# A change to a kernel

A Trainium2 kernel in Tile for eight cores. Each change is traced through the code before it is run; then its result is given, and at the end why.

## The inputs

From the reference program:

~~~python
kernel_name = 'mk_decoder_preln_d1_seqx_r4_b7de1d'
~~~

The reference program's inputs, by name, type and shape, before any split over the cores:

~~~text
x: bfloat16 [2, 512, 1024]
ctx_4096: bfloat16 [2, 1024, 1024]
L0_attn_W_in: bfloat16 [4096, 1024]
L0_attn_conv_w: bfloat16 [2048, 4]
L0_attn_conv_b: bfloat16 [2048]
L0_attn_Wx: bfloat16 [96, 2048]
L0_attn_dt_ln_w: bfloat16 [64]
L0_attn_b_ln_w: bfloat16 [16]
L0_attn_c_ln_w: bfloat16 [16]
L0_attn_Wdt: bfloat16 [2048, 64]
L0_attn_dt_bias: bfloat16 [2048]
L0_attn_A: bfloat16 [2048, 16]
L0_attn_D_param: bfloat16 [2048]
L0_attn_W_out: bfloat16 [1024, 2048]
L0_xattn_x1_scale: bfloat16 [1]
L0_xattn_x1_zp: bfloat16 [1]
L0_xattn_x2_scale: bfloat16 [1]
L0_xattn_x2_zp: bfloat16 [1]
L0_ffn_w_gate: bfloat16 [2752, 1024]
L0_ffn_w_up: bfloat16 [2752, 1024]
L0_ffn_w_down: bfloat16 [1024, 2752]
~~~

## The kernel

This version passes the check below. Parts that the changes do not touch are left out, as marked.

~~~python
from contextlib import ExitStack
import concourse.bass as bass
import concourse.tile as tile
from concourse import mybir
BF = mybir.dt.bfloat16
F16 = mybir.dt.float16
F32 = mybir.dt.float32
U8 = mybir.dt.uint8
ALU = mybir.AluOpType
ACT = mybir.ActivationFunctionType
AX = mybir.AxisListType
ALL = [list(range(8))]
# ... lines 13 to 31 left out
def kernel(tc: tile.TileContext, ins: dict, outs: list) -> None:
    nc = tc.nc
    V, S, G, T = nc.vector, nc.scalar, nc.gpsimd, nc.tensor
    out = outs[0]
    pid = nc.partition_id()
    q = pid % 4
    b4 = (pid // 4) * 4
    es = ExitStack()
    P = es.enter_context(tc.sbuf_pool(name="P", bufs=1))
# ... lines 41 to 45 left out
    psT = es.enter_context(tc.psum_pool(name="psT", bufs=2))
    def bank():
        return psA.tile([128, 512], F32, name="bank")
    def ybank():
        return psY.tile([128, 512], F32, name="ybank")
    def tbank(dt=BF):
        return psT.tile([128, 1024], dt, name="tbank")
    def bcast(stream, dst, src, pattern="R p f -> S p R f", kind="repeat"):
        with tc.collective(replica_groups=ALL, shared_outs=[dst], sems=1, stream=stream) as cc:
            inc = cc.remote_dma_broadcast_einops(dst, src, remote_sem=cc.sems[0], **{kind: pattern})
            cc.wait_inc(cc.sems[0], inc, acquire=[dst])
    ident = P.tile([128, 128], BF, name="ident")
    ident16 = P.tile([128, 128], F16, name="ident16")
    ones = P.tile([128, 128], BF, name="ones")
    mhalf = P.tile([128, 8], F32, name="mhalf")
    nmagic = P.tile([128, 1], F32, name="nmagic")
    qs_b = P.tile([128, 4], BF, name="qs_b")
    qs = P.tile([128, 4], F32, name="qs")
    qinv = P.tile([128, 4], F32, name="qinv")
    nzp = P.tile([128, 2], F32, name="nzp")
    s12 = P.tile([128, 1], F32, name="s12")
    s11 = P.tile([128, 1], F32, name="s11")
    A_sb = P.tile([128, 4, 16], F32, name="A_sb")
    vecs = P.tile([128, 12], F32, name="vecs")
    diagD = P.tile([128, 4, 128], BF, name="diagD")
    wdtT = P.tile([64, 4, 128], BF, name="wdtT")
    dtT = P.tile([64, 512], BF, name="dtT")
    bcn = P.tile([128, 4, 32], BF, name="bcn")
    CT = P.tile([16, 512], BF, name="CT")
    u = P.tile([128, 4, 512], BF, name="u")
# ... lines 76 to 83 stand in the diff
    for y in ys:
        V.memset(y[:], 0.0)
    V.memset(nmagic[:], -MAGIC)
    G.affine_select(out=ident[:], in_=ones[:], compare_op=ALU.is_equal, fill=0.0, base=0,
                    pattern=[[-1, 128]], channel_multiplier=1)
    S.preload_act_table_set("silu_and_others")
# ... lines 90 to 120 stand in the diff
    def load_ctx(k):
        nc.sync.dma_start(out=craw[k][:], in_=ctx[0, k * 128:(k + 1) * 128, :])
    def load_gu(raw, nm):
        nc.sync.dma_start(out=raw[:, 0:2, :], in_=ins[nm][0:256, :].rearrange("(i p) k -> p i k", p=128))
        nc.sync.dma_start(out=raw[0:88, 2, :], in_=ins[nm][256:344, :])
    cw_b = R.tile([128, 4, 4], BF, name="cw_b")
    vec_b = R.tile([12, 128], BF, name="vec_b")
    wx_b = R.tile([96, 512], BF, name="wx_b")
    wdt_b = R.tile([128, 4, 64], BF, name="wdt_b")
# ... lines 130 to 138 stand in the diff
    nc.gpsimd.dma_start(out=vec_b[4:8, :], in_=ins["L0_attn_dt_bias"].ap().rearrange("(c p) -> c p", p=128))
    nc.gpsimd.dma_start(out=vec_b[8:12, :], in_=ins["L0_attn_D_param"].ap().rearrange("(c p) -> c p", p=128))
    for i, nm in enumerate(("x1_scale", "x1_zp", "x2_scale", "x2_zp")):
        nc.sync.dma_start(out=qs_b[:, i:i + 1], in_=ins["L0_xattn_" + nm][:].partition_broadcast(128))
# ... lines 143 to 163 stand in the diff
            V.tensor_scalar(ve[:], mv[:, 1:2], 1e-5, None, op0=ALU.add)
        else:
            V.tensor_scalar(ve[:], mv[:, 1:2], 1e-5, s2, op0=ALU.add, op1=ALU.mult)
        rs = pool.tile([128, 1], F32, name="rs" + tag)
        G.tensor_tensor(rs[:], ve[:], mhalf[:, 0:1], op=ALU.pow)
        return rs
# ... lines 170 to 192 stand in the diff
            pin[c] = bank()
        for k in range(8):
            T.matmul(pin[c][:, hf * 256:(hf + 1) * 256], wT[c][:, k, :], xT[:, k, hf * 256:(hf + 1) * 256],
                     start=(k == 0), stop=(k == 7))
    def evac_up(c):
# ... lines 198 to 263 stand in the diff
    def scale_fin(am, n, w, tag):
        if n > 1:
            V.tensor_reduce(am[0:w, n:n + 1], am[0:w, 0:n], axis=AX.X, op=ALU.max)
        a = am[0:w, n:n + 1] if n > 1 else am[0:w, 0:1]
        sw = RW.tile([128, 1], F32, name="sw" + tag)
        V.tensor_scalar(sw[0:w, :], a, 1.0 / 127.0, 1e-8, op0=ALU.mult, op1=ALU.max)
        iw = RW.tile([128, 1], F32, name="iw" + tag)
        V.reciprocal(iw[0:w, :], sw[0:w, :])
# ... lines 272 to 360 stand in the diff
    gate_silu(1, pg1)
    ms = R2.tile([128, 12], F32, name="ms")
    V.tensor_reduce(ms[:, 0:4], sq[:, :, 0:64], axis=AX.X, op=ALU.add)
    V.tensor_scalar(ms[:, 0:4], ms[:, 0:4], 1.0 / 64, 1e-6, op0=ALU.mult, op1=ALU.add)
    rss = R2.tile([128, 12], F32, name="rss")
    G.tensor_tensor(rss[:, 0:4], ms[:, 0:4], mhalf[:, 0:4], op=ALU.pow)
    V.tensor_reduce(ms[:, 4:12].rearrange("p (j h) -> p j h", j=4),
# ... lines 368 to 406 stand in the diff
                    bcw[:].rearrange("p (h n) -> p h n", h=2).unsqueeze(1).to_broadcast([128, 4, 2, 16]), op=ALU.mult)
    V.tensor_tensor(bcn[:], pss3[:, :, 64:96], sc[:].rearrange("p j h n -> p j (h n)"), op=ALU.mult)
    ptc = tbank()
    for j in range(4):
        T.transpose(ptc[0:16, j * 128:(j + 1) * 128], bcn[:, j, 16:32], ident[:])
    for n0, n1 in ((1, 2), (2, 4), (4, 8), (8, 12), (12, 16)):
        for j in range(4):
            G.affine_select(out=dB[:, j, n0:n1, :],
# ... lines 415 to 432 stand in the diff
            T.matmul(py[c][:], diagD[:, c, :], u[:, c, :], start=True, stop=False)
        pb = bank()
        for j in range(4):
# ... lines 436 to 508 stand in the diff
        O = O_es.enter_context(tc.sbuf_pool(name="O", bufs=1, side="right", reuse_waits="tile"))
# ... lines 510 to 520 stand in the diff
            po.append(bank())
        for hf in range(2):
            T.matmul(po[hf][:], ident[:], xo[:, hf * 512:(hf + 1) * 512], start=True, stop=False)
    def out_proj(c):
        for hf in range(2):
            for s in range(4):
                m = T.matmul(po[hf][:].rearrange("p (r o) -> p r o", r=4),
# ... lines 528 to 590 stand in the diff
            nk = min(8, nblk - k0)
            pt = tbank(dt)
            for k in range(nk):
                T.transpose(pt[:, k * 128:(k + 1) * 128], src[:, (k0 + k) * 128:(k0 + k + 1) * 128], idt[:])
# ... lines 595 to 600 stand in the diff
        V.bn_stats(st[:, hf, :], po[hf][:])
    mv = Q.tile([128, 2], F32, name="mv2")
    V.bn_aggr(mv[:], st[:])
    rs = pow_rs(mv, Q, "2", s11[:])
    nb2 = Q.tile([128, 2], F32, name="nb2")
    V.tensor_scalar(nb2[:, 1:2], mv[:, 0:1], -1.0, None, op0=ALU.mult)
    V.tensor_scalar(nb2[:, 0:1], nb2[:, 1:2], rs[:], qs[:, 1:2], op0=ALU.mult, op1=ALU.add)
    xq8 = Q.tile([128, 1024], U8, name="xq8")
    xq = Q.tile([128, 1024], BF, name="xq", tag="xi")
    V.tensor_scalar(xq8[:, 0:512], po[0][:], rs[:], nb2[:, 0:1], op0=ALU.mult, op1=ALU.add)
    S.activation(xq8[:, 512:1024], po[1][:], ACT.Identity, bias=nb2[:, 0:1], scale=rs[:])
    V.tensor_scalar(xq[:, 0:512], xq8[:, 0:512], qs[:, 1:2], None, op0=ALU.subtract)
    S.activation(xq[:, 512:1024], xq8[:, 512:1024], ACT.Identity, bias=nzp[:, 0:1])
    for hf in range(2):
        S.copy(x1[:, hf * 512:(hf + 1) * 512], po[hf][:])
    xqT = Q.tile([128, 1024], BF, name="xqT", tag="xT")
    def evac_plain(dst):
        def f(eng, o, src, w):
            (V.tensor_copy if eng is V else S.copy)(dst[:, o:o + w], src)
        return f
    def evac_magic(dst):
        def f(eng, o, src, w):
            if eng is V:
                V.tensor_scalar(dst[:, o:o + w], src, MAGIC, None, op0=ALU.subtract)
            else:
                S.activation(dst[:, o:o + w], src, ACT.Identity, bias=nmagic[:])
        return f
    transpose_rows(xq, 8, BF, ident, evac_plain(xqT))
    xx = Q.tile([128, 1032], F32, name="x2")
    halves = (xx[:, 0:512], xx[:, 516:1028])
    mm = Q.tile([128, 4], F32, name="mm")
    st = Q.tile([128, 2, 6], F32, name="st3")
    for hf in range(2):
        ps = bank()
        for k in range(8):
            m = T.matmul(ps[:], xqT[:, k * 128:(k + 1) * 128], ctxq[:, k, hf * 512:(hf + 1) * 512], start=(k == 0), stop=(k == 7))
        xh = halves[hf]
        V.scalar_tensor_tensor(xh, ps[:], s12[:], x1[:, hf * 512:(hf + 1) * 512], op0=ALU.mult, op1=ALU.add)
        V.bn_stats(st[:, hf, :], xh)
# ... lines 640 to 647 stand in the diff
    c3 = Q.tile([128, 4], F32, name="c3")
    V.tensor_reduce(mm[:, 0:1], xx[:, 516:1029], axis=AX.X, op=ALU.max)
    V.tensor_reduce(mm[:, 1:2], xx[:, 515:1028], axis=AX.X, op=ALU.min)
# ... lines 651 to 660 stand in the diff
        ix = Q.tile([128, 1], F32, name="ix" + tag)
        V.reciprocal(ix[:], sx[:])
        return sx, ix
    V.tensor_tensor(mm[:, 2:3], mv[:, 0:1], mm[:, 1:2], op=ALU.subtract)
    V.scalar_tensor_tensor(mm[:, 3:4], mm[:, 0:1], mv[:, 0:1], mm[:, 2:3], op0=ALU.subtract, op1=ALU.max)
    sx = Q.tile([128, 1], F32, name="sx3")
    V.tensor_scalar(sx[:], mm[:, 3:4], c3[:, 1:2], 1e-8, op0=ALU.mult, op1=ALU.max)
    ix = Q.tile([128, 1], F32, name="ix3")
    V.reciprocal(ix[:], sx[:])
    a3 = Q.tile([128, 2], F32, name="a3")
    V.tensor_tensor(a3[:, 0:1], rs[:], ix[:], op=ALU.mult)
    V.tensor_scalar(a3[:, 1:2], c3[:, 0:1], a3[:, 0:1], MAGIC, op0=ALU.mult, op1=ALU.add)
    x16 = Q.tile([128, 1024], F16, name="x16")
    V.tensor_scalar(x16[:, 0:512], halves[0], a3[:, 0:1], a3[:, 1:2], op0=ALU.mult, op1=ALU.add)
# ... lines 675 to 681 stand in the diff
        pg = bank()
        for k in range(8):
            T.matmul(pg[:, 0:344], xiT[:, k * 128:(k + 1) * 128], wg[:, r, k * 344:(k + 1) * 344], start=(k == 0), stop=(k == 7))
        sgm = Q.tile([128, 344], F32, name="sgm", bufs=2)
        S.activation(sgm[:], pg[:, 0:344], ACT.Silu, scale=sx[:])
        for a, b in (((0, 256), (256, 344)) if r == 7 else ((0, 344),)):
            pu = bank()
            for k in range(8):
                m = T.matmul(pu[:, a:b], xiT[:, k * 128:(k + 1) * 128], wu[:, r, k * 344 + a:k * 344 + b],
                             start=(k == 0), stop=(k == 7))
            hv = h[:, r * 344 + a:r * 344 + b]
# ... lines 693 to 709 stand in the diff
    with tc.collective(replica_groups=ALL, shared_outs=[og[:, f, :, :] for f in range(4)], sems=4, stream="out") as cc:
        for f in range(4):
            ps = bank()
            for k in range(22):
                T.matmul(ps[:, 0:256].rearrange("p (r o) -> p r o", r=2), hT[:, k * 128:(k + 1) * 128],
                         wd[:, 2 * f:2 * f + 2, k * 128:(k + 1) * 128], start=(k == 0), stop=(k == 21))
            cs = slice(f * 256, (f + 1) * 256)
            V.scalar_tensor_tensor(o[:, cs], ps[:, 0:256], sh[:], halves[f // 2][:, f % 2 * 256:f % 2 * 256 + 256],
                                   op0=ALU.mult, op1=ALU.add)
            inc = cc.remote_dma_broadcast_einops(og[:, f, :, :], o[:, cs], remote_sem=cc.sems[f], repeat="R p f -> S p R f")
            cc.wait_inc(cc.sems[f], inc, acquire=[og[:, f, :, :]])
            (nc.sync if f % 2 else nc.scalar).dma_start(out=of[:, :, cs], in_=og[:, f, :, :])
    es.close()
~~~

## The check

Each version is built for the chip and then run in the instruction-level simulator with its race detector on. The run must end, and the outputs must be finite and agree with the reference within bounds. A version can fail by a data race, a semaphore race, a deadlock, NaN or inf, wrong values, a read of memory that it has not written, or a refusal by the build. The simulator fills memory that was never written with NaN and refuses most reads of bytes that still belong to an earlier tile. Tile gives a tile its slot at its first write; tiles of one tag take their slots in the order in which the code first writes them, while other ready work may be reordered; a deadlock over slots is found when the kernel is built.

## Change 1, to the kernel above

~~~diff
--- before.py
+++ after.py
@@ -76,8 +76,10 @@
     gate = P.tile([128, 4, 512], BF, name="gate")
     xo = P.tile([128, 1024], BF, name="xo")
     yrecv = [P.tile([128, 8, 128], BF, name=f"yrecv{c}") for c in range(4)]
-    wg = P.tile([128, 8, 8 * 344], BF, name="wg")
     ys = [P.tile([128, 2, 512], BF, name=f"ys{i}") for i in range(2)]
+    snds = {}
+    def new_snd(tag):
+        snds[tag] = P.tile([128, 2816], BF, name="snd_" + tag, tag="snd", bufs=2)
     ctxq = XP.tile([128, 8, 1024], BF, name="ctxq")
     V.memset(ones[:], 1.0)
     V.memset(mhalf[:], -0.5)
@@ -90,31 +92,33 @@
     PE_E, ACT_E, DVE_E, POOL_E, SP_E = (mybir.EngineType.PE, mybir.EngineType.Activation, mybir.EngineType.DVE,
                                         mybir.EngineType.Pool, mybir.EngineType.SP)
     def keep_warm(n):
-        ps = ybank()
+        ps = bank()
         for _ in range(n):
             m = T.matmul(ps[:].rearrange("p (a t) -> p a t", a=4), ones[:], ones[:].unsqueeze(1).to_broadcast([128, 4, 128]), start=True, stop=True)
         return m
     RW_es, P2_es = ExitStack(), ExitStack()
-    RW = RW_es.enter_context(tc.sbuf_pool(name="RW", bufs=1))
+    RW = RW_es.enter_context(tc.sbuf_pool(name="RW", bufs=1, side="right"))
+    raw_g = RW.tile([128, 3, 1024], BF, name="raw_g", tag="gd", bufs=1)
     raw_u = RW.tile([128, 3, 1024], BF, name="raw_u")
-    raw_d = RW.tile([128, 2752], BF, name="raw_d")
     R2 = P2_es.enter_context(tc.sbuf_pool(name="PRE2", bufs=1, side="right"))
     xT = R2.tile([128, 8, 512], BF, name="xT")
     wTg = R2.tile([128, 4, 8, 128], BF, name="wTg")
     raw_o = R2.tile([128, 2048], BF, name="raw_o")
+    craw67 = [R2.tile([128, 1024], BF, name=f"craw{k}") for k in (6, 7)]
     R = PRE_es.enter_context(tc.sbuf_pool(name="PRE", bufs=1))
     x_sb = R.tile([128, 4, 1024], BF, name="x_sb")
-    xns = [R.tile([128, 1024], BF, name=f"xn{i}") for i in range(2)]
-    dconv = R.tile([128, 2, 4, 128], BF, name="dconv")
+    xns = [R.tile([128, 1024], BF, name=f"xn{i}") for i in range(4)]
+    dconv = R.tile([128, 3, 4, 128], BF, name="dconv")
     up = [R.tile([128, 516], BF, name=f"up{c}") for c in range(4)]
-    wi = [R.tile([128, 1024], BF, name=f"wi{c}", tag="wi", bufs=4) for c in range(8)]
+    wi = [R.tile([128, 1024], BF, name=f"wi{c}") for c in range(8)]
     wT = [R.tile([128, 8, 128], BF, name=f"wT{c}") for c in range(4)]
-    raw_g = R.tile([128, 3, 1024], BF, name="raw_g")
-    craw = [R.tile([128, 1024], BF, name=f"craw{k}", tag="craw", bufs=4) for k in range(8)]
-    acc = [R.tile([128, 512], F32, name=f"acc{c}") for c in range(2)]
+    craw = [R.tile([128, 1024], BF, name=f"craw{k}") for k in range(6)] + craw67
+    acc = R.tile([128, 512], F32, name="acc")
     ms_all = tc.manual_schedule(engines={PE_E, ACT_E, DVE_E, POOL_E, SP_E})
     ms_all.__enter__()
     x, W_in, ctx = ins["x"], ins["L0_attn_W_in"], ins["ctx_4096"]
+    def load_x(j):
+        nc.sync.dma_start(out=x_sb[:, j, :], in_=x[0, j * 128:(j + 1) * 128, :])
     def load_wi(c):
         row = (c // 4) * 2048 + (c % 4) * 128
         nc.sync.dma_start(out=wi[c][:], in_=W_in[bass.ds(q * 512 + row, 128), :])
@@ -130,9 +134,11 @@
     A_b = R.tile([128, 4, 16], BF, name="A_b")
     bcw_b = R.tile([128, 32], BF, name="bcw_b")
     dtw_b = R.tile([64, 1], BF, name="dtw_b")
-    for j in range(4):
-        nc.sync.dma_start(out=x_sb[:, j, :], in_=x[0, j * 128:(j + 1) * 128, :])
-    for c in range(4):
+    for j in range(3):
+        load_x(j)
+    load_wi(0)
+    load_x(3)
+    for c in range(1, 4):
         load_wi(c)
     nc.gpsimd.dma_start(out=cw_b[:], in_=ins["L0_attn_conv_w"].ap().rearrange("(c p) k -> p c k", p=128))
     nc.gpsimd.dma_start(out=vec_b[0:4, :], in_=ins["L0_attn_conv_b"].ap().rearrange("(c p) -> c p", p=128))
@@ -143,21 +149,19 @@
     nc.sync.dma_start(out=wx_b[:], in_=ins["L0_attn_Wx"][:, :])
     load_ctx(0)
     load_gu(raw_g, "L0_ffn_w_gate")
-    for k in range(1, 4):
-        load_ctx(k)
+    load_ctx(1)
+    load_ctx(2)
+    load_gu(raw_u, "L0_ffn_w_up")
     for c in range(4, 8):
         load_wi(c)
+    load_ctx(3)
     load_ctx(4)
-    load_ctx(5)
     nc.sync.dma_start(out=wdt_b[:], in_=ins["L0_attn_Wdt"].ap().rearrange("(c p) r -> p c r", p=128))
     nc.sync.dma_start(out=dtw_b[:], in_=ins["L0_attn_dt_ln_w"].ap().rearrange("(r o) -> r o", o=1))
     nc.sync.dma_start(out=bcw_b[:, 0:16], in_=ins["L0_attn_b_ln_w"][:].partition_broadcast(128))
     nc.sync.dma_start(out=bcw_b[:, 16:32], in_=ins["L0_attn_c_ln_w"][:].partition_broadcast(128))
-    load_gu(raw_u, "L0_ffn_w_up")
     nc.sync.dma_start(out=A_b[:], in_=ins["L0_attn_A"].ap().rearrange("(c p) n -> p c n", p=128))
-    nc.sync.dma_start(out=raw_d[:], in_=ins["L0_ffn_w_down"][:, :])
-    load_ctx(6)
-    load_ctx(7)
+    load_ctx(5)
     def pow_rs(mv, pool, tag, s2=None):
         ve = pool.tile([128, 1], F32, name="ve" + tag)
         if s2 is None:
@@ -170,23 +174,28 @@
     lst = [R.tile([128, 2, 6], F32, name=f"stx{j}") for j in range(4)]
     lmv = [R.tile([128, 2], F32, name=f"mvx{j}") for j in range(4)]
     lrs = [None] * 4
+    a1 = R.tile([128, 4], F32, name="a1")
     def bn(j, i):
         V.bn_stats(lst[j][:, i, :], x_sb[:, j, i * 512:(i + 1) * 512])
     def fin(j):
         V.bn_aggr(lmv[j][:], lst[j][:])
         lrs[j] = pow_rs(lmv[j], R, f"x{j}")
+    def norm_x(j):
+        if j == 1:
+            V.tensor_scalar(xns[j][:], x_sb[:, j, :], a1[:, 1:2], lrs[j][:], op0=ALU.add, op1=ALU.mult)
+        else:
+            V.tensor_scalar(xns[j][:], x_sb[:, j, :], lmv[j][:, 0:1], lrs[j][:], op0=ALU.subtract, op1=ALU.mult)
     def t_x(j, eng):
-        V.tensor_scalar(xns[j % 2][:], x_sb[:, j, :], lmv[j][:, 0:1], lrs[j][:], op0=ALU.subtract, op1=ALU.mult)
         pt = psY.tile([128, 1024], BF, name="ybank")
         for k in range(8):
-            T.transpose(pt[:, k * 128:(k + 1) * 128], xns[j % 2][:, k * 128:(k + 1) * 128], ident[:])
+            T.transpose(pt[:, k * 128:(k + 1) * 128], xns[j][:, k * 128:(k + 1) * 128], ident[:])
         return lambda: eng(xT[:, :, j * 128:(j + 1) * 128], pt[:].rearrange("p (k t) -> p k t", k=8))
     def t_wi(c, eng):
         pt = tbank()
         for k in range(8):
             T.transpose(pt[:, k * 128:(k + 1) * 128], wi[c][:, k * 128:(k + 1) * 128], ident[:])
         dst = wT[c][:] if c < 4 else wTg[:, c - 4, :, :]
-        eng(dst.rearrange("p k t -> p (k t)"), pt[:])
+        return lambda: eng(dst.rearrange("p k t -> p (k t)"), pt[:])
     pin = {}
     def inproj(c, hf):
         if hf == 0:
@@ -198,66 +207,76 @@
         S.copy(up[c][:, 4:516], pin[c][:])
     for c in range(4):
         V.memset(up[c][:, 0:4], 0.0)
-    keep_warm(12)
+    keep_warm(14)
+    S.activation(xns[1][:], x_sb[:, 1, :], ACT.Copy, accum_out=a1[:, 0:1])
     bn(0, 0)
     bn(0, 1)
     fin(0)
-    bn(1, 0)
+    V.tensor_scalar(a1[:, 1:2], a1[:, 0:1], -1.0 / 1024, None, op0=ALU.mult)
+    S.activation(xns[1][:], x_sb[:, 1, :], ACT.Square, bias=a1[:, 1:2], accum_out=a1[:, 2:3])
+    bn(2, 0)
+    norm_x(0)
+    bn(2, 1)
+    V.tensor_scalar(a1[:, 3:4], a1[:, 2:3], 1.0 / 1024, 1e-5, op0=ALU.mult, op1=ALU.add)
+    lrs[1] = R.tile([128, 1], F32, name="rsx1")
+    G.tensor_tensor(lrs[1][:], a1[:, 3:4], mhalf[:, 0:1], op=ALU.pow)
+    fin(2)
+    bn(3, 0)
+    norm_x(1)
+    t_wi(0, S.copy)()
+    keep_warm(2)
     t_x(0, S.copy)()
-    t_wi(0, S.copy)
-    bn(1, 1)
-    fin(1)
-    bn(2, 0)
-    ev1 = t_x(1, V.tensor_copy)
-    bn(2, 1)
-    fin(2)
-    ev1()
-    t_wi(1, S.copy)
-    bn(3, 0)
-    inproj(0, 0)
-    t_wi(2, S.copy)
-    inproj(1, 0)
-    ev2 = t_x(2, V.tensor_copy)
+    keep_warm(1)
+    ew1 = t_wi(1, S.copy)
+    keep_warm(1)
+    t_x(1, S.copy)()
+    ew1()
+    norm_x(2)
     bn(3, 1)
     fin(3)
-    ev2()
+    t_wi(2, S.copy)()
+    ex2 = t_x(2, V.tensor_copy)
+    G.affine_select(out=dconv[:], in_=cw_b[:, 1:4, :].unsqueeze(3).to_broadcast([128, 3, 4, 128]),
+                    compare_op=ALU.is_equal, fill=0.0, base=0, pattern=[[0, 3], [0, 4], [-1, 128]], channel_multiplier=1)
+    ex2()
+    norm_x(3)
+    V.tensor_copy(qs[:], qs_b[:])
+    V.reciprocal(qinv[:], qs[:])
+    V.tensor_scalar(nzp[:, 0:1], qs[:, 1:2], -1.0, None, op0=ALU.mult)
+    V.tensor_scalar(nzp[:, 1:2], qs[:, 3:4], -1.0, None, op0=ALU.mult)
+    inproj(0, 0)
+    ew3 = t_wi(3, V.tensor_copy)
+    ex3 = t_x(3, V.tensor_copy)
+    ew3()
+    ex3()
+    inproj(1, 0)
+    wxT = R.tile([128, 4, 96], BF, name="wxT")
+    pt = tbank()
+    T.transpose(pt[:, 0:12], vec_b[:], ident[0:12, 0:12])
+    for c in range(4):
+        T.transpose(pt[:, 128 + c * 96:128 + (c + 1) * 96], wx_b[:, c * 128:(c + 1) * 128], ident[0:96, 0:96])
+    V.tensor_copy(vecs[:], pt[:, 0:12])
+    S.copy(wxT[:].rearrange("p c t -> p (c t)"), pt[:, 128:512])
     inproj(2, 0)
-    t_wi(3, S.copy)
-    cw = R.tile([128, 4, 4], F32, name="cw")
-    V.tensor_copy(cw[:], cw_b[:])
-    t_x(3, V.tensor_copy)()
     inproj(3, 0)
+    cw = R.tile([128, 4], F32, name="cw")
+    V.tensor_copy(cw[:], cw_b[:, 0, :])
+    V.tensor_mul(s12[:], qs[:, 0:1], qs[:, 2:3])
+    V.tensor_mul(s11[:], qs[:, 0:1], qs[:, 0:1])
     inproj(0, 1)
     evac_up(0)
     inproj(1, 1)
     evac_up(1)
-    for c in (2, 3):
-        G.affine_select(out=dconv[:, c - 2, :, :], in_=cw_b[:, c, :].unsqueeze(2).to_broadcast([128, 4, 128]),
-                        compare_op=ALU.is_equal, fill=0.0, base=0, pattern=[[0, 4], [-1, 128]], channel_multiplier=1)
-    pt = tbank()
-    T.transpose(pt[:, 0:12], vec_b[:], ident[0:12, 0:12])
-    V.tensor_copy(vecs[:], pt[:, 0:12])
-    V.tensor_copy(qs[:], qs_b[:])
-    V.reciprocal(qinv[:], qs[:])
-    V.tensor_mul(s12[:], qs[:, 0:1], qs[:, 2:3])
-    V.tensor_mul(s11[:], qs[:, 0:1], qs[:, 0:1])
-    V.tensor_scalar(nzp[:, 0:1], qs[:, 1:2], -1.0, None, op0=ALU.mult)
-    V.tensor_scalar(nzp[:, 1:2], qs[:, 3:4], -1.0, None, op0=ALU.mult)
     def ctx_quant(k):
         q8 = R.tile([128, 1024], U8, name="q8c", bufs=2)
         G.tensor_scalar(q8[:], craw[k][:], qinv[:, 2:3], qs[:, 3:4], op0=ALU.mult, op1=ALU.add)
         G.tensor_scalar(ctxq[:, k, :], q8[:], 1.0, nzp[:, 1:2], op0=ALU.mult, op1=ALU.add)
-    def conv_v(c):
-        V.tensor_scalar(acc[c][:], up[c][:, 1:513], cw[:, c, 0:1], None, op0=ALU.mult)
-        for k in range(1, 4):
-            V.scalar_tensor_tensor(acc[c][:], up[c][:, 1 + k:513 + k], cw[:, c, k:k + 1], acc[c][:],
-                                   op0=ALU.mult, op1=ALU.add)
     def silu_u(c, src):
         S.activation(u[:, c, :], src, ACT.Silu, bias=vecs[:, c:c + 1])
     def conv_pe(c):
         pc = ybank()
         for k in range(4):
-            T.matmul(pc[:], dconv[:, c - 2, k, :], up[c][:, 1 + k:513 + k], start=(k == 0), stop=(k == 3))
+            T.matmul(pc[:], dconv[:, c - 1, k, :], up[c][:, 1 + k:513 + k], start=(k == 0), stop=(k == 3))
         return pc
     def absmax(am, i, p, w):
         V.tensor_reduce(am[0:w, i:i + 1], p, axis=AX.X, op=ALU.max, apply_absolute_value=True)
@@ -272,89 +291,81 @@
         return sw, iw
     GU = ((0, 128), (128, 128), (256, 88))
     DCH = ((0, 1024), (1024, 2048), (2048, 2752))
-    DAM = ((0, 552), (552, 1104), (1104, 1656), (1656, 2208), (2208, 2752))
     am_g = [RW.tile([128, 1], F32, name=f"amg{i}") for i in range(3)]
     am_u = [RW.tile([128, 1], F32, name=f"amu{i}") for i in range(3)]
     am_d = RW.tile([128, 8], F32, name="amd")
-    for i, (r0, w) in enumerate(GU[:2]):
-        absmax(am_g[i], 0, raw_g[0:w, i, :], w)
-    G.affine_select(out=diagD[:], in_=vecs[:, 8:12].unsqueeze(2).to_broadcast([128, 4, 128]),
-                    compare_op=ALU.is_equal, fill=0.0, base=0, pattern=[[0, 4], [-1, 128]], channel_multiplier=1)
-    conv_v(0)
-    wxT = R.tile([128, 4, 96], BF, name="wxT")
-    pt = tbank()
-    for c in range(4):
-        T.transpose(pt[:, c * 96:(c + 1) * 96], wx_b[:, c * 128:(c + 1) * 128], ident[0:96, 0:96])
-    S.copy(wxT[:].rearrange("p c t -> p (c t)"), pt[:, 0:384])
-    inproj(2, 1)
-    evac_up(2)
-    conv_v(1)
-    inproj(3, 1)
-    evac_up(3)
-    silu_u(0, acc[0][:])
-    pc2 = conv_pe(2)
-    silu_u(2, pc2[:])
-    pc3 = conv_pe(3)
-    silu_u(3, pc3[:])
-    silu_u(1, acc[1][:])
-    absmax(am_g[2], 0, raw_g[0:88, 2, :], 88)
-    pw = bank()
-    for j in range(4):
-        for i, c in enumerate((0, 2, 3, 1)):
-            T.matmul(pw[:, j * 96:(j + 1) * 96], u[:, c, j * 128:(j + 1) * 128], wxT[:, c, :],
-                     start=(i == 0), stop=(i == 3))
-    part = R.tile([128, 384], BF, name="part")
-    V.tensor_copy(part[:], pw[:, 0:384])
-    for k in range(3):
-        ctx_quant(k)
-    recv = R.tile([128, 8, 384], BF, name="recv")
-    bcast("ssm", recv[:], part[:])
-    nc.sync.dma_start(out=raw_o[:], in_=ins["L0_attn_W_out"][:, :])
-    nc.sync.dma_start(out=xo[:], in_=x[0, bass.ds(q * 128, 128), :])
-    for k in range(3, 5):
-        ctx_quant(k)
-    for c in range(4, 8):
-        t_wi(c, S.copy)
-    def gate_mm(c):
-        ps = psT.tile([128, 512], F32, name="tbank")
-        for k in range(8):
-            T.matmul(ps[:], wTg[:, c, k, :], xT[:, k, :], start=(k == 0), stop=(k == 7))
-        return ps
-    def gate_silu(c, ps):
-        return S.activation(gate[:, c, :], ps[:], ACT.Silu)
-    def trans_gu(raw, tag):
-        snd = P.tile([128, 2816], BF, name="snd_" + tag, tag="snd", bufs=2)
-        sv = snd[:, 0:2752].rearrange("p (k o) -> p k o", k=8)
-        for i, (r0, w) in enumerate(GU):
-            pt = tbank()
-            for k in range(8):
-                T.transpose(pt[:, k * 128:k * 128 + w], raw[0:w, i, k * 128:(k + 1) * 128], ident[0:w, 0:w])
-            S.copy(sv[:, :, r0:r0 + w], pt[:].rearrange("p (k o) -> p k o", k=8)[:, :, 0:w])
-        return snd
-    gate_silu(0, gate_mm(0))
-    for i, (r0, w) in enumerate(GU):
+    scales = {}
+    def absmax_gu(raw, am, i):
+        absmax(am[i], 0, raw[0:GU[i][1], i, :], GU[i][1])
+    def quant_g(i):
+        r0, w = GU[i]
         sw, iw = scale_fin(am_g[i], 1, w, f"g{i}")
         t16 = R.tile([128, 1024], F16, name="t16", bufs=2)
         V.tensor_scalar(t16[0:w, :], raw_g[0:w, i, :], iw[0:w, :], MAGIC, op0=ALU.mult, op1=ALU.add)
         V.tensor_scalar(raw_g[0:w, i, :], t16[0:w, :], MAGIC, sw[0:w, :], op0=ALU.subtract, op1=ALU.mult)
-    sg = trans_gu(raw_g, "g")
-    bcw = R2.tile([128, 32], F32, name="bcw")
-    V.tensor_copy(bcw[:], bcw_b[:])
+    for i in range(3):
+        absmax_gu(raw_g, am_g, i)
+    ctx_quant(0)
+    G.affine_select(out=diagD[:], in_=vecs[:, 8:12].unsqueeze(2).to_broadcast([128, 4, 128]),
+                    compare_op=ALU.is_equal, fill=0.0, base=0, pattern=[[0, 4], [-1, 128]], channel_multiplier=1)
+    for k in range(1, 4):
+        ctx_quant(k)
+    V.tensor_scalar(acc[:], up[0][:, 1:513], cw[:, 0:1], None, op0=ALU.mult)
+    for k in range(1, 4):
+        V.scalar_tensor_tensor(acc[:], up[0][:, 1 + k:513 + k], cw[:, k:k + 1], acc[:], op0=ALU.mult, op1=ALU.add)
+    inproj(2, 1)
+    evac_up(2)
+    pc1 = conv_pe(1)
+    inproj(3, 1)
+    silu_u(1, pc1[:])
+    evac_up(3)
+    pc2 = conv_pe(2)
+    pc3 = conv_pe(3)
+    silu_u(0, acc[:])
+    silu_u(2, pc2[:])
+    silu_u(3, pc3[:])
+    absmax_gu(raw_u, am_u, 0)
+    eg = t_wi(4, S.copy)
+    pw = bank()
+    for i, c in enumerate((1, 0, 2, 3)):
+        for j in range(4):
+            T.matmul(pw[:, j * 96:(j + 1) * 96], u[:, c, j * 128:(j + 1) * 128], wxT[:, c, :],
+                     start=(i == 0 and j == 0), stop=(i == 3 and j == 3))
+    eg()
+    part = R.tile([128, 384], BF, name="part")
+    V.tensor_copy(part[:], pw[:, 0:384])
+    recv = R.tile([128, 8, 384], BF, name="recv")
+    bcast("ssm", recv[:], part[:])
+    gatem = R.tile([1, 8], F32, name="gatem")
+    ctx_quant(4)
+    for c in range(5, 8):
+        t_wi(c, S.copy)()
+    def gate_mm(c, ps, k0=0, k1=8):
+        for k in range(k0, k1):
+            T.matmul(ps[:], wTg[:, c, k, :], xT[:, k, :], start=(k == 0), stop=(k == 7))
+    def gate_silu(c, ps):
+        return S.activation(gate[:, c, :], ps[:], ACT.Silu)
+    pg0, pg1 = bank(), bank()
+    gate_mm(0, pg0)
+    gate_silu(0, pg0)
+    for i in range(3):
+        quant_g(i)
     pt = tbank()
     for c in range(4):
         T.transpose(pt[0:64, c * 128:(c + 1) * 128], wdt_b[:, c, :], ident[:])
+    bcw = R2.tile([128, 32], F32, name="bcw")
+    V.tensor_copy(bcw[:], bcw_b[:])
     dtw = R.tile([64, 1], F32, name="dtw")
     V.tensor_copy(dtw[:], dtw_b[:])
     V.tensor_scalar(wdtT[:].rearrange("p c t -> p (c t)"), pt[0:64, 0:512], dtw[:], None, op0=ALU.mult)
     V.tensor_copy(A_sb[:], A_b[:])
     V.tensor_copy(ident16[:], ident[:])
-    for i, (r0, w) in enumerate(GU[:2]):
-        absmax(am_u[i], 0, raw_u[0:w, i, :], w)
+    gate_mm(1, pg1, 0, 5)
     pss = bank()
     for r in range(4):
         T.matmul(pss[:, 0:384], ident[:], recv[:, bass.ds(b4 + r, 1), :].rearrange("p a t -> p (a t)"),
                  start=(r == 0), stop=(r == 3))
-    pg1 = gate_mm(1)
+    gate_mm(1, pg1, 5, 8)
     pss3 = pss[:, 0:384].rearrange("p (j f) -> p j f", j=4)
     sq = R2.tile([128, 4, 96], F32, name="sq")
     S.activation(sq[:].rearrange("p j f -> p (j f)"), pss[:, 0:384], ACT.Square)
@@ -368,39 +379,39 @@
                     sq[:, :, 64:96].rearrange("p j (h n) -> p j h n", h=2), axis=AX.X, op=ALU.add)
     V.tensor_scalar(ms[:, 4:12], ms[:, 4:12], 1.0 / 16, 1e-6, op0=ALU.mult, op1=ALU.add)
     G.tensor_tensor(rss[:, 4:12], ms[:, 4:12], mhalf[:], op=ALU.pow)
-    absmax(am_d, 0, raw_d[:, DAM[0][0]:DAM[0][1]], 128)
+    pg2 = bank()
+    gate_mm(2, pg2)
+    gate_silu(2, pg2)
     dtn = R2.tile([128, 4, 64], BF, name="dtn")
     V.tensor_tensor(dtn[:], pss3[:, :, 0:64], rss[:, 0:4].unsqueeze(2).to_broadcast([128, 4, 64]), op=ALU.mult)
     ptd = tbank()
     for j in range(4):
         T.transpose(ptd[0:64, j * 128:(j + 1) * 128], dtn[:, j, :], ident[:])
     V.tensor_copy(dtT[:], ptd[0:64, 0:512])
-    absmax(am_d, 1, raw_d[:, DAM[1][0]:DAM[1][1]], 128)
-    ctx_quant(5)
-    q8r = [R2.tile([128, 1024], U8, name=f"q8r{k}") for k in range(2)]
-    for k in range(6, 8):
-        S.activation(q8r[k - 6][:], craw[k][:], ACT.Identity, bias=qs[:, 3:4], scale=qinv[:, 2:3])
     PRE_es.close()
+    WG = es.enter_context(tc.sbuf_pool(name="WG", bufs=1, reuse_waits="tile"))
     SC = SC_es.enter_context(tc.sbuf_pool(name="SC", bufs=1, reuse_waits="tile"))
     dB = SC.tile([128, 4, 16, 128], BF, name="dB")
     dl = [SC.tile([128, 512], F32, name=f"dl{c}") for c in range(4)]
     duT = [SC.tile([128, 4, 128], BF, name=f"duT{c}") for c in range(4)]
     Cb = SC.tile([128, 16, 512], BF, name="Cb")
-    def delta_mm(c):
-        ps = psT.tile([128, 512], F32, name="tbank")
+    wg = WG.tile([128, 8, 8 * 344], BF, name="wg")
+    def delta_mm(c, ps):
         T.matmul(ps[:], wdtT[:, c, :], dtT[:], start=True, stop=True)
         return ps
     def softplus(c, ps):
         S.activation(dl[c][:], ps[:], ACT.Softplus, bias=vecs[:, 4 + c:5 + c])
-    def make_du(c, eng, ev):
+    def make_du(c, eng):
         du = SC.tile([128, 512], BF, name=f"du{c}", tag="du", bufs=1)
         eng.tensor_tensor(du[:], dl[c][:], u[:, c, :], op=ALU.mult)
+        return du
+    def trans_du(c, du):
         pt = tbank()
         for j in range(4):
             T.transpose(pt[:, j * 128:(j + 1) * 128], du[:, j * 128:(j + 1) * 128], ident[:])
-        return lambda: ev(duT[c][:].rearrange("p j d -> p (j d)"), pt[:, 0:512])
+        return duT[c][:].rearrange("p j d -> p (j d)"), pt[:, 0:512]
     S.preload_act_table_set("softplus")
-    softplus(0, delta_mm(0))
+    softplus(0, delta_mm(0, psT.tile([128, 512], F32, name="tbank")))
     S.preload_act_table_set("exp_and_others")
     sc = R2.tile([128, 4, 2, 16], F32, name="sc")
     V.tensor_tensor(sc[:], rss[:, 4:12].rearrange("p (j h) -> p j h", j=4).unsqueeze(3).to_broadcast([128, 4, 2, 16]),
@@ -415,18 +426,22 @@
                             in_=bcn[:, j, n0:n1].unsqueeze(2).to_broadcast([128, n1 - n0, 128]),
                             compare_op=ALU.is_equal, fill=0.0, base=0,
                             pattern=[[0, n1 - n0], [-1, 128]], channel_multiplier=1)
-    ev = make_du(0, V, V.tensor_copy)
     for j in range(4):
         V.tensor_scalar(dB[:, j, 0, :], ident[:], bcn[:, j, 0:1], None, op0=ALU.mult)
-    ev()
     V.tensor_copy(CT[:], ptc[0:16, 0:512])
+    du = make_du(0, V)
+    V.tensor_copy(*trans_du(0, du))
     cdram = DR.tile([16, 512], BF, name="cdram")
     nc.sync.dma_start(out=cdram[:], in_=CT[:])
     for n0 in range(0, 16, 4):
         nc.sync.dma_start(out=Cb[:, n0:n0 + 4, :], in_=cdram[n0:n0 + 4, :].partition_broadcast(128))
+    nc.sync.dma_start(out=raw_o[:], in_=ins["L0_attn_W_out"][:, :])
+    load_ctx(6)
+    load_ctx(7)
+    nc.sync.dma_start(out=xo[:], in_=x[0, bass.ds(q * 128, 128), :])
     ms_all.__exit__(None, None, None)
     py = [None] * 4
-    hs, exps, pool_mult = {}, {}, {}
+    hs, hcs, exps, pool_mult = {}, {}, {}, {}
     def step(c, n):
         if n == 0:
             py[c] = ybank()
@@ -436,73 +451,89 @@
             T.matmul(pb[:, j * 128:(j + 1) * 128], duT[c][:, j, :], dB[:, j, n, :], start=True, stop=True)
         dA = SC.tile([128, 512], F32, name=f"dA{c}_{n}", tag="dA", bufs=5)
         exps[c, n] = S.activation(dA[:], dl[c][:], ACT.Exp, scale=A_sb[:, c, n:n + 1])
-        h = SC.tile([128, 512], BF, name=f"h{c}_{n}", tag="h", bufs=7)
+        h = SC.tile([128, 512], BF, name=f"h{c}_{n}", tag="h", bufs=6)
         V.tensor_tensor_scan(h[:], dA[:], pb[:], 0.0, op0=ALU.mult, op1=ALU.add)
         hs[c, n] = h
     def times_c(c, n, eng):
         hC = SC.tile([128, 512], BF, name=f"hC{c}_{n}", tag="hC", bufs=3)
         pool_mult[c, n] = eng.tensor_tensor(hC[:], hs[c, n][:], Cb[:, n, :], op=ALU.mult)
-        T.matmul(py[c][:], ident[:], hC[:], start=False, stop=(n == 15))
+        hcs[c, n] = hC
+    def add_y(c, n):
+        T.matmul(py[c][:], ident[:], hcs[c, n][:], start=False, stop=(n == 15))
     def finish_c(c):
         y = ys[c % 2]
-        V.tensor_tensor(y[:, bass.ds(pid // 4, 1), :].rearrange("p a t -> p (a t)"), py[c][:], gate[:, c, :], op=ALU.mult)
+        yv = y[:, bass.ds(pid // 4, 1), :].rearrange("p a t -> p (a t)")
+        if c == 3:
+            V.scalar_tensor_tensor(yv, py[c][:], 0.5, gate[:, c, :], op0=ALU.mult, op1=ALU.mult)
+        else:
+            V.tensor_tensor(yv, py[c][:], gate[:, c, :], op=ALU.mult)
         bcast("y", yrecv[c][:], y[:].rearrange("p a (s t) -> p (a s) t", s=4), "R p S f -> S p R f", "rearrange")
+    def gate3():
+        ps = psT.tile([128, 512], F32, name="tbank")
+        gate_mm(3, ps)
+        th = R2.tile([128, 512], BF, name="th")
+        S.activation(th[:], ps[:], ACT.Tanh, scale=0.5)
+        return lambda: V.scalar_tensor_tensor(gate[:, 3, :], th[:], 1.0, ps[:], op0=ALU.add, op1=ALU.mult)
+    dps = {}
+    def deltas():
+        for c in (1, 2):
+            dps[c] = delta_mm(c, psT.tile([128, 512], F32, name="tbank"))
+        dps[3] = delta_mm(3, ybank())
     def visit():
         S.preload_act_table_set("softplus")
         for c in range(1, 4):
-            softplus(c, delta_mm(c))
-        S.preload_act_table_set("silu_and_others")
-        for c in range(2, 4):
-            gate_silu(c, gate_mm(c))
+            softplus(c, dps[c])
         S.preload_act_table_set("exp_and_others")
-    scales = {}
     q8w = RW.tile([128, 1024], mybir.dt.int8, name="q8w")
+    raw_d = []
     def quant1(raw, w, kk, key):
         S.activation(q8w[0:w, 0:kk], raw, ACT.Copy, scale=scales[key][1][0:w, :])
     def quant2(raw, w, kk, key):
         S.activation(raw, q8w[0:w, 0:kk], ACT.Copy, scale=scales[key][0][0:w, :])
-    wo_snd = P.tile([128, 2816], BF, name="snd_o", tag="snd", bufs=2)
+    def trans_gu(raw, tag, i):
+        if i == 0:
+            new_snd(tag)
+        r0, w = GU[i]
+        pt = tbank()
+        for k in range(8):
+            T.transpose(pt[:, k * 128:k * 128 + w], raw[0:w, i, k * 128:(k + 1) * 128], ident[0:w, 0:w])
+        sv = snds[tag][:, 0:2752].rearrange("p (k o) -> p k o", k=8)
+        return lambda: S.copy(sv[:, :, r0:r0 + w], pt[:].rearrange("p (k o) -> p k o", k=8)[:, :, 0:w])
     def trans_o(k0):
+        if k0 == 0:
+            new_snd("o")
         pt = tbank()
         for k in range(8):
             T.transpose(pt[:, k * 128:(k + 1) * 128], raw_o[:, (k0 + k) * 128:(k0 + k + 1) * 128], ident[:])
-        S.copy(wo_snd[:, k0 * 128:(k0 + 8) * 128], pt[:])
-    def ctx_tail(k):
-        S.activation(ctxq[:, k, :], q8r[k - 6][:], ACT.Identity, bias=nzp[:, 1:2])
-    snds = {}
-    def new_snd(tag):
-        snds[tag] = P.tile([128, 2816], BF, name="snd_" + tag, tag="snd", bufs=2)
-    def trans_u(i):
-        if i == 0:
-            new_snd("u")
-        r0, w = GU[i]
-        pt = tbank()
-        for k in range(8):
-            T.transpose(pt[:, k * 128:k * 128 + w], raw_u[0:w, i, k * 128:(k + 1) * 128], ident[0:w, 0:w])
-        sv = snds["u"][:, 0:2752].rearrange("p (k o) -> p k o", k=8)
-        S.copy(sv[:, :, r0:r0 + w], pt[:].rearrange("p (k o) -> p k o", k=8)[:, :, 0:w])
+        return lambda: S.copy(snds["o"][:, k0 * 128:(k0 + 8) * 128], pt[:])
+    q8r = R2.tile([128, 1024], U8, name="q8r")
+    def ctx_a(k):
+        S.activation(q8r[:], craw[k][:], ACT.Identity, bias=qs[:, 3:4], scale=qinv[:, 2:3])
+    def ctx_b(k):
+        S.activation(ctxq[:, k, :], q8r[:], ACT.Identity, bias=nzp[:, 1:2])
+    def load_d():
+        raw_d.append(RW.tile([128, 3072], BF, name="raw_d", tag="gd", bufs=1))
+        nc.sync.dma_start(out=raw_d[0][:, 0:2752], in_=ins["L0_ffn_w_down"][:, :])
     def trans_d(k0):
         if k0 == 0:
             new_snd("d")
+            G.memset(snds["d"][64:128, 21 * 128:22 * 128], 0.0)
         sd = snds["d"]
         pt = tbank()
         nk = min(8, 22 - k0)
         for k in range(nk):
             w = min(128, 2752 - (k0 + k) * 128)
-            T.transpose(pt[0:w, k * 128:(k + 1) * 128], raw_d[:, (k0 + k) * 128:(k0 + k) * 128 + w], ident[:])
+            T.transpose(pt[0:w, k * 128:(k + 1) * 128], raw_d[0][:, (k0 + k) * 128:(k0 + k) * 128 + w], ident[:])
         if k0 + nk == 22:
             S.copy(sd[:, k0 * 128:21 * 128], pt[:, 0:(nk - 1) * 128])
             S.copy(sd[0:64, 21 * 128:22 * 128], pt[0:64, (nk - 1) * 128:nk * 128])
-            G.memset(sd[64:128, 21 * 128:22 * 128], 0.0)
         else:
             S.copy(sd[:, k0 * 128:(k0 + nk) * 128], pt[:, 0:nk * 128])
-    def dve_scales():
-        for i in range(2, 5):
-            absmax(am_d, i, raw_d[:, DAM[i][0]:DAM[i][1]], 128)
-        absmax(am_u[2], 0, raw_u[0:88, 2, :], 88)
+    def u_scales():
         for i, (r0, w) in enumerate(GU):
+            if i > 0:
+                absmax_gu(raw_u, am_u, i)
             scales["u", i] = scale_fin(am_u[i], 1, w, f"u{i}")
-        scales["d"] = scale_fin(am_d, 5, 128, "d")
     holder = {}
     def open_out():
         P2_es.close()
@@ -510,11 +541,11 @@
         holder["wout"] = O.tile([128, 8, 16, 128], BF, name="wout")
     def send_wout():
         wout_f = holder["wout"][:].rearrange("p r k o -> p r (k o)")
-        with tc.issue_after(pool_mult[2, 1].ins):
-            bcast("wo", wout_f, wo_snd[:, 0:2048])
+        with tc.issue_after(pool_mult[2, 3].ins):
+            bcast("wo", wout_f, snds["o"][:, 0:2048])
     def send_wg():
-        with tc.issue_after(pool_mult[0, 5].ins):
-            bcast("wg", wg[:], sg[:, 0:2752])
+        with tc.issue_after(pool_mult[1, 6].ins):
+            bcast("wg", wg[:], snds["g"][:, 0:2752])
     po = []
     def open_po():
         for hf in range(2):
@@ -528,63 +559,97 @@
                              yrecv[c][:, bass.ds(b4 + s, 1), :].rearrange("p a t -> p (a t)"),
                              holder["wout"][:, 4 * hf:4 * hf + 4, s * 4 + c, :], start=False, stop=(c == 3 and s == 3))
         return m
-    def dus(c):
-        return lambda: make_du(c, G, S.copy)()
-    acts = {
-        (0, 3): [dve_scales],
-        (0, 12): [visit],
-        (0, 14): [dus(1)],
-        (1, 2): [lambda: trans_o(0), lambda: trans_o(8)],
-        (1, 4): [lambda: ctx_tail(6)],
-        (1, 6): [lambda: ctx_tail(7)],
-        (1, 10): [dus(2)],
-        (1, 15): [open_out],
-        (2, 0): [lambda: trans_u(0)],
-        (2, 3): [lambda: trans_u(1)],
-        (2, 5): [lambda: trans_u(2), send_wout],
-        (2, 10): [dus(3)],
-        (3, 0): [open_po],
-        (3, 1): [lambda: trans_d(0), lambda: out_proj(0)],
-        (3, 3): [lambda: trans_d(8)],
-        (3, 5): [lambda: trans_d(16), lambda: out_proj(1)],
-        (3, 10): [lambda: out_proj(2)],
-    }
-    qq = []
-    for i, (r0, w) in enumerate(GU):
-        for f in (quant1, quant2):
-            qq.append(lambda f=f, i=i, w=w: f(raw_u[0:w, i, :], w, 1024, ("u", i)))
-    for a, b in DCH:
-        for f in (quant1, quant2):
-            qq.append(lambda f=f, a=a, b=b: f(raw_d[:, a:b], 128, b - a, "d"))
-    for c, n in ((1, 7), (1, 8), (1, 9), (1, 11), (1, 12), (1, 14), (2, 6), (2, 7), (2, 9), (2, 11), (2, 13), (2, 15)):
-        acts.setdefault((c, n), []).append(qq.pop(0))
-    on_dve = {(0, 11), (0, 15), (1, 5), (1, 13), (2, 7), (3, 2), (3, 8), (3, 14), (3, 15)}
-    with tc.manual_schedule(engines={ACT_E, DVE_E}):
-        for c in range(4):
-            for n in range(16):
+    dus = {}
+    def du_a(c):
+        dus[c] = make_du(c, G)
+    def du_b(c):
+        S.copy(*trans_du(c, dus[c]))
+    later = {}
+    def put(key, f):
+        later[key] = f()
+    def run(key):
+        later.pop(key)()
+    acts = {}
+    def at(c, n, f, *a):
+        acts.setdefault((c, n), []).append(lambda: f(*a))
+    def quant_u(i, f):
+        w = GU[i][1]
+        f(raw_u[0:w, i, :], w, 1024, ("u", i))
+    at(0, 4, put, "g3", gate3)
+    at(0, 6, run, "g3")
+    at(0, 8, u_scales)
+    at(0, 10, deltas)
+    at(0, 13, visit)
+    at(0, 14, du_a, 1)
+    at(0, 15, du_b, 1)
+    for i in range(3):
+        at(1, 2 + i, put, f"g{i}", lambda i=i: trans_gu(raw_g, "g", i))
+        at(1, 3 + i, run, f"g{i}")
+    at(1, 6, load_d)
+    at(1, 7, put, "o0", lambda: trans_o(0))
+    at(1, 8, run, "o0")
+    at(1, 8, put, "o8", lambda: trans_o(8))
+    at(1, 9, run, "o8")
+    at(1, 9, ctx_a, 6)
+    at(1, 11, ctx_b, 6)
+    at(1, 12, ctx_a, 7)
+    at(1, 14, ctx_b, 7)
+    at(1, 10, du_a, 2)
+    at(1, 12, du_b, 2)
+    at(1, 15, open_out)
+    at(2, 4, send_wout)
+    for i in range(3):
+        at(2, 3 + 3 * i, quant_u, i, quant1)
+        at(2, 4 + 3 * i, quant_u, i, quant2)
+        at(2, 5 + 3 * i, put, f"u{i}", lambda i=i: trans_gu(raw_u, "u", i))
+        at(2, 6 + 3 * i, run, f"u{i}")
+    at(2, 12, du_a, 3)
+    at(2, 14, du_b, 3)
+    at(3, 2, open_po)
+    at(3, 3, out_proj, 0)
+    at(3, 5, out_proj, 1)
+    at(3, 11, out_proj, 2)
+    on_dve = {(0, 0), (0, 1), (0, 2), (0, 11), (0, 15), (1, 5), (1, 13), (2, 7), (3, 2), (3, 8), (3, 14), (3, 15)}
+    LAG = 2
+    with tc.manual_schedule(engines={PE_E, ACT_E, DVE_E}):
+        for i in range(64 + LAG):
+            c, n = divmod(i, 16)
+            if i < 64:
                 for f in acts.get((c, n), ()):
                     f()
                 step(c, n)
                 if c == 0 and 6 <= n < 9:
                     times_c(0, n - 6, V)
-                if (c, n) == (0, 9):
-                    send_wg()
                 if not (c == 0 and n < 3):
                     times_c(c, n, V if (c, n) in on_dve else G)
-                if n == 3 and c > 0:
-                    finish_c(c - 1)
+                if (c, n) == (1, 7):
+                    send_wg()
+            if i >= LAG + 6 and i - LAG - 6 < 3:
+                add_y(0, i - LAG - 6)
+            if i >= LAG + 3:
+                add_y(*divmod(i - LAG, 16))
+            if n == 3 and 0 < c < 4:
+                finish_c(c - 1)
         finish_c(3)
-    mo = out_proj(3)
-    with tc.issue_after(exps[3, 15].ins):
+        for i, (a, b) in enumerate(DCH):
+            absmax(am_d, i, raw_d[0][:, a:b], 128)
+        scales["d"] = scale_fin(am_d, 3, 128, "d")
         S.preload_act_table_set("silu_and_others")
-    with tc.issue_after(mo.ins):
+        a, b = DCH[0]
+        quant1(raw_d[0][:, a:b], 128, b - a, "d")
+        q8d = SC.tile([128, 1024], mybir.dt.int8, name="q8d", tag="du", bufs=1)
+        quant2(raw_d[0][:, a:b], 128, b - a, "d")
+        for i in (1, 2):
+            a, b = DCH[i]
+            G.tensor_scalar(q8d[:, 0:b - a], raw_d[0][:, a:b], scales["d"][1][:], 0.0, op0=ALU.mult, op1=ALU.add)
+            G.tensor_scalar(raw_d[0][:, a:b], q8d[:, 0:b - a], scales["d"][0][:], 0.0, op0=ALU.mult, op1=ALU.add)
         keep_warm(9)
-    su, sd = snds["u"], snds["d"]
+        mo = out_proj(3)
+        keep_warm(4)
     SC_es.close()
-    RW_es.close()
     WU = es.enter_context(tc.sbuf_pool(name="WU", bufs=1, reuse_waits="tile"))
     wu = WU.tile([128, 8, 2752], BF, name="wu", offset=0)
-    bcast("wu", wu[:], su[:, 0:2752])
+    bcast("wu", wu[:], snds["u"][:, 0:2752])
     Q = es.enter_context(tc.sbuf_pool(name="Q", bufs=1, reuse_waits="tile"))
     def transpose_rows(src, nblk, dt, idt, evac):
         for k0 in range(0, nblk, 8):
@@ -595,6 +660,8 @@
             m = nk // 2 * 128
             evac(V, k0 * 128, pt[:, 0:m], m)
             evac(S, k0 * 128 + m, pt[:, m:nk * 128], nk * 128 - m)
+    ms_post = tc.manual_schedule(engines={PE_E, ACT_E, DVE_E})
+    ms_post.__enter__()
     x1 = Q.tile([128, 1024], F32, name="x1")
     st = Q.tile([128, 2, 6], F32, name="st2")
     for hf in range(2):
@@ -640,8 +707,9 @@
         if hf == 0:
             V.tensor_reduce(xx[:, 1028:1029], xh, axis=AX.X, op=ALU.max)
             V.tensor_reduce(xx[:, 515:516], xh, axis=AX.X, op=ALU.min)
-    with tc.issue_after(m.ins):
-        keep_warm(15)
+    for k0 in (0, 8, 16):
+        trans_d(k0)
+    keep_warm(10)
     mv = Q.tile([128, 2], F32, name="mv3")
     V.bn_aggr(mv[:], st[:])
     rs = pow_rs(mv, Q, "3")
@@ -651,10 +719,11 @@
     V.tensor_scalar(c3[:, 0:1], mv[:, 0:1], -1.0, None, op0=ALU.mult)
     V.tensor_scalar(c3[:, 1:2], rs[:], 1.0 / 127.0, None, op0=ALU.mult)
     O_es.close()
+    RW_es.close()
     X_es.close()
     O2 = es.enter_context(tc.sbuf_pool(name="O2", bufs=1, side="right", reuse_waits="tile"))
     wd = O2.tile([128, 8, 22 * 128], BF, name="wd")
-    bcast("wd", wd[:], sd[:])
+    bcast("wd", wd[:], snds["d"][:])
     def q_scale(amax, tag):
         sx = Q.tile([128, 1], F32, name="sx" + tag)
         V.tensor_scalar(sx[:], amax, 1.0 / 127.0, 1e-8, op0=ALU.mult, op1=ALU.max)
@@ -675,7 +744,7 @@
     S.activation(x16[:, 512:1024], halves[1], ACT.Identity, bias=a3[:, 1:2], scale=a3[:, 0:1])
     xiT = Q.tile([128, 1024], BF, name="xiT", tag="xT")
     transpose_rows(x16, 8, F16, ident16, evac_magic(xiT))
-    h = Q.tile([128, 2752], BF, name="hh")
+    h = O2.tile([128, 2752], BF, name="hh")
     hm = Q.tile([128, 9], F32, name="hm")
     nh = 0
     for r in range(8):
@@ -693,17 +762,17 @@
             V.scalar_tensor_tensor(hv, pu[:, a:b], sx[:], sgm[:, a:b], op0=ALU.mult, op1=ALU.mult)
             V.tensor_reduce(hm[:, nh:nh + 1], hv, axis=AX.X, op=ALU.max, apply_absolute_value=True)
             nh += 1
-    with tc.issue_after(m.ins):
-        keep_warm(6)
+    keep_warm(6)
     am = Q.tile([128, 1], F32, name="am4")
     V.tensor_reduce(am[:], hm[:], axis=AX.X, op=ALU.max)
     sh, ih = q_scale(am[:], "4")
-    h16 = Q.tile([128, 2816], F16, name="h16")
+    h16 = O2.tile([128, 2816], F16, name="h16")
     G.memset(h16[:, 2752:2816], MAGIC)
     for a, b in DCH:
         V.tensor_scalar(h16[:, a:b], h[:, a:b], ih[:], MAGIC, op0=ALU.mult, op1=ALU.add)
-    hT = Q.tile([128, 22 * 128], BF, name="hT")
+    hT = O2.tile([128, 22 * 128], BF, name="hT")
     transpose_rows(h16, 22, F16, ident16, evac_magic(hT))
+    ms_post.__exit__(None, None, None)
     og = WU.tile([128, 4, 8, 256], BF, name="og", offset=0)
     o = Q.tile([128, 1024], BF, name="o", tag="xi")
     of = out.rearrange("b t d -> (b t) d").rearrange("(r p) d -> p r d", p=128)
~~~

### Trace

1. Hunks in diff order.
 - `wg` leaves P; `new_snd` (tag `snd`, two slots) moves up.
 - `keep_warm` takes `bank()`; RW goes to the right side; `raw_g` joins RW under tag `gd`; `craw67` goes into PRE2; `wi`, `craw` and `xns` get one slot each; `dconv` holds three channel blocks; `acc` is one tile.
 - The load order changes; `load_ctx(6)`, `load_ctx(7)` and `raw_d` leave the early part.
 - Row block 1 is normalised through ACT sums in `a1`; `t_wi` returns its evacuation.
 - The in-projection order, the conv split (channel 0 on DVE, 1 to 3 on PE) and the list of `ctx_quant` calls change.
 - `pw` has one start flag; `pg0`, `pg1`, `pg2` come from `bank()`.
 - WG opens after PRE closes; `h` drops from 7 to 6 slots; `add_y` lags by 2; gate 3 uses Tanh.
 - `raw_d` reuses `gd`; `acts` is rebuilt; `q8d` uses tag `du`.
 - `trans_d` moves into the post part; RW closes later; `h`, `h16`, `hT` go to O2.

2. Space in the scan, with 32-byte padding. P: 768 + 256 + 256 + 64 + 1024 + 1024 + 1024 + 256 + 1024 + 4096 + 4096 + 2048 + 8192 + 4096 + 11264 = 39488. `ctxq` 16384, `wg` 44032. SC: 16384 + 8192 + 4096 + 16384 + 1024 + 10240 + 6144 + 3072 = 65536. RW: 12288 + 1024 + 672 = 13984. `wout` 32768. Sum 212192, against 224 - 16 KiB = 212992, the figure the Trainium skill's SBUF page gives as usable. It fits by a few hundred bytes, as far as the printed tiles go.

3. Row block 1: `a1[:, 0]` is the sum, `a1[:, 1]` is -sum/1024, Square with that bias sums the squared deviations, and `a1[:, 3]` is variance + 1e-5. `norm_x(1)` adds `a1[:, 1:2]` and multiplies by `lrs[1]`. All columns are written before they are read, and the values agree with bn.

4. Does `pw` lose partial sums? `start=(i == 0 and j == 0)` clears the whole bank's bits once; (0,1), (0,2), (0,3) find clear bits and overwrite, and i = 1 to 3 add. The Trainium skill's PSUM page names this idiom (first_mm only on the first matmul in the bank, disjoint columns). Sound.

5. Can six `h` slots stop DVE? At i = 6, `step(0, 6)` needs a seventh tile, and `times_c(0, 0, V)` stands behind it on DVE. `times_c(0, 3)` on Pool, emitted at i = 3, is h3's only reader and frees its slot. Slots come from a free pool, so h6 can take h3's. `hC`, three slots: order n3, n4, n5, n0, n6, n1, n7, n2, n8. n0 needs `add_y(0, 3)`, emitted at i = 5; n1 needs `add_y(0, 5)` at i = 7, behind only `step(0, 7)`'s matmuls; n2 needs `add_y(0, 6)` at i = 8. A middle trip such as (1, 8) needs `add_y(1, 5)` from (1, 7). The last, `add_y(3, 15)`, runs at i = 65. No cycle shows.

6. PSUM tags. `gate3` holds one `tbank` from (0,4) to (0,6); `deltas` holds two from (0,10) until `visit` at (0,13), with no other `tbank` between; `du_b(1)` at (0,15) follows. `dps[3]` takes a `ybank` beside `py[0]` and is read at (0,13), ahead of `py[1]` at (1,0). The pool sizes of psA and psY are in left-out lines.

7. Tag `snd`: g at (1,3), o at (1,8), u at (2,6) after the wg send, d after the wo send. `raw_g` is last read by the transposes at (1,4); `load_d` at (1,6) takes its slot. `raw_d` is filled to column 2752 and read only to there. `snd_d`'s last block gets partitions 64 to 127 from the memset and 0 to 63 from the copy.

8. Tanh gate: `(th + 1) * ps`, then 0.5 in `finish_c(3)`, equals ps times sigmoid(ps). Tanh is in `exp_and_others`, by the Trainium skill's ScalarE page. Values hold.

9. `ctxq`: who writes each of the eight k blocks? Before, `range(3)` gave 0 to 2, `range(3, 5)` gave 3 and 4, `ctx_quant(5)` gave 5, and `ctx_tail` gave 6 and 7. The new version has `ctx_quant(0)`, `for k in range(1, 4): ctx_quant(k)` for 1, 2, 3, then `ctx_quant(4)`. In the scan `ctx_a(6)`, `ctx_b(6)`, `ctx_a(7)` and `ctx_b(7)` write 6 and 7.

10. Does anything write block 5? The line `-    ctx_quant(5)` is removed along with the `q8r` block in front of `PRE_es.close()`. `load_ctx(5)` still fills `craw[5]`, but no added line reads it. The unchanged text between the hunks (the `ms`/`rss` lines, the `ptc` transposes, the diagonal products) does not touch `ctxq`. The scan's `at(...)` list names only 6 and 7 for the context. `craw[5]` lies in PRE, which is closed after that, and no later line quantises it.

11. Where is it read? `T.matmul(ps[:], xqT[:, k * 128:(k + 1) * 128], ctxq[:, k, hf * 512:(hf + 1) * 512], ...)` runs k = 0 to 7. At hf = 0, k = 5 it takes `ctxq[:, 5, 0:512]`, 1024 bytes per partition that the kernel never wrote. `ctxq` has no memset. The fill there is NaN in the simulator, on every core and every schedule.

12. Remaining places. `q8d` (1024 bytes) fits the `du` slot after `du_b(3)`. In the post part, left P + WG + WU is 127552; the right side is 63136 while XP, RW and O are open and 61824 with O2, leaving about 22,100 for a Q near 19000. `gatem` is never used. `on_dve`'s (0,0) to (0,2) only repeat what the branch already does.

13. Weighing: scheduling, slots, PSUM flags and space hold on the printed lines; the six-slot `h` tag is the tightest of them. One fault is certain on every schedule: context block 5 is loaded but never quantised, and the cross-attention matmul at k = 5 reads unwritten bytes of `ctxq`. The forecast is a failure as a read of never-written memory at that matmul.

Verdict before the run: it reads memory that it has not written, or goes out of bounds (chance of passing: 4 in 100).

### Result

The version read memory that it had not written, or went out of bounds.

~~~text
concourse.bass_interp.WorkerFailure: Worker process crashed during simulation: 1 (exit code 1), 2 (exit code 1), 3 (exit code 1), 4 (exit code 1), 5 (exit code 1), 6 (exit code 1), 7 (exit code 1), 8 (exit code 1)
Worker 1 raised RuntimeError: Attempt to read data for sbuf tensor ctxq_145 (id: 33) accessed memory that's uninitialized
(The other workers' errors are in this exception's `raised`, and on stderr.)
~~~

## Trying a fix

Steps 10 and 11 already found this fault: the message's `ctxq_145` is the tile `ctxq`, whose block 5 has no writer since `-    ctx_quant(5)`. All eight workers report failure. A repair can quantise `craw[5]` before `PRE_es.close()`; beside `ctx_quant(4)` the tile is open.

~~~diff
--- before.py
+++ after.py
@@ -339,4 +339,5 @@
     gatem = R.tile([1, 8], F32, name="gatem")
     ctx_quant(4)
+    ctx_quant(5)
     for c in range(5, 8):
         t_wi(c, S.copy)()
~~~

The new call gives `ctxq` its block 5, so all eight blocks are written before the matmul over k = 0 to 7. It adds no slot: `q8c` keeps its two slots and `craw[5]` is already loaded by an SP load without a dependency on Pool. Pool gains two instructions in order, with no circular wait seen. The risk that remains is a second fault behind the first, in the six `h` slots, the tight space total or the post part. Chance of passing: 82 in 100.

The patched version passed the check.

The patched version passed: the run confirms that quantising `craw[5]` into `ctxq` block 5 cures the fault and that no second one stops the check; it was not run on a chip. The patch gives up no part of the change and adds no wait between engines beyond those of its own data. Ahead of `PRE_es.close()`, where the call stood before the change, would do as well by the code.

## Why change 1 failed

The deciding rule comes from the check's text: a version can fail by a read of memory that it has not written. A DMA that fills a source tile does not count as a write of the tile computed from it. Before the change, the `ctx_quant(5)` call ahead of `PRE_es.close()` kept this read covered.

A chip would be harmed: by the code, the product would take leftover SBUF bytes in place of context block 5, so the output would be wrong (not run).

The trace in hindsight. The forecast was right and by the real cause. Steps 9 to 11 decided it: the writers of the eight `ctxq` blocks were listed, block 5 was left without one, and its read was found at k = 5.

Recounted: P 39488, SC 65536, RW 13984 and the sum 212192 all hold.

Step 2 covers only printed tiles, and step 6 leaves the psA and psY sizes to left-out lines. The crash came in simulation, so the build had accepted the space and slots. The patched version differs only in one added line and passes, which settles the doubts on the `h` slots, PSUM and the Tanh gate for the simulator.

To carry over. When a change regroups a list of per-block calls across several places, write down which index each new call covers and compare the set with the range of the loop that reads the buffer; a load that is still issued does not show that its block is still processed.
